# Transformer layer: grouped sliding-window attention with sinks, ternary-weight feed-forward

A Trainium2 kernel in raw Bass, and a series of changes to it. Each change is traced through the code, then its result is given.

The kernel runs one layer over `B` 8 batches of 512 rows by 256 columns: setup turns the feed-forward weights ternary, a first `Fori` does attention into `x_all`, and a second does the feed-forward into `f_out`. With `NKV` 4, `KM` 2, `KO` 8 and `KF` 8, each batch has `UNITS` 16 attention units and `JOBS` 22 jobs, transposes and products, that alternate between the two `ps_job` banks. The tensor engine multiplies float32r operands split into hi and lo parts; the scalar engine writes hi parts and exponentials, the vector engine lo parts, maxima and reciprocals, the pool engine powers and scaling, and the sync engine moves data. Every hand-over is a counting semaphore, and many of them are given a starting value by memsets of `gate` columns, so that the first waits on free buffers pass. The `setup`, `attn` and `ffn` scopes reuse the same SBUF bytes one after another, with `setup_done` and `job_free` between them.

## The inputs

The reference program's inputs, by name, type and shape:

~~~text
L0_attn_X: float32 [8, 512, 256]
L0_attn_Wq: float32 [256, 1024]
L0_attn_Wk: float32 [256, 256]
L0_attn_Wv: float32 [256, 256]
L0_attn_Wo: float32 [1024, 256]
L0_ffn_ln1_g: float32 [256]
L0_ffn_ln1_b: float32 [256]
L0_ffn_w1: float32 [1024, 256]
L0_ffn_b1: float32 [1024]
L0_ffn_ln2_g: float32 [1024]
L0_ffn_ln2_b: float32 [1024]
L0_ffn_w2: float32 [256, 1024]
L0_ffn_b2: float32 [256]
~~~

## The kernel

This version passes the check below.

~~~python
from contextlib import ExitStack
import concourse.bass as bass
from concourse import mybir
P = 128
F32 = mybir.dt.float32
F32R = mybir.dt.float32r
BF16 = mybir.dt.bfloat16
ALU = mybir.AluOpType
ACT = mybir.ActivationFunctionType
WINDOW = 64
SINK = 4
HD = 64
LN_EPS = 1e-5
MASKED = -1.0e30
TINY = 1.1754943508222875e-38
BIG = 3.0e38
def layer_kernel(nc, X, Wq, Wk, Wv, Wo, ln1_g, ln1_b, w1, b1, ln2_g, ln2_b, w2, b2, out):
    B, T, D = X.shape
    NH = Wq.shape[1] // HD
    NKV = Wk.shape[1] // HD
    REP = NH // NKV
    HID = w1.shape[0]
    NQ = T // P
    KD = D // P
    KF = HID // P
    KO = NH * HD // P
    KM = NKV * HD // P
    HALO = WINDOW + SINK
    KEYS = P + HALO
    EXT = NQ * KEYS
    HALF = EXT // 2
    UNITS = NQ * NKV
    SCALE = 1.0 / HD ** 0.5
    assert T % P == 0 and REP == 4 and NQ == 4 and KD == 2 and P == 2 * WINDOW
    x_tiles = X.rearrange("b (n p) d -> p (b n) d", p=P)
    out_tiles = out.rearrange("b (n p) d -> p (b n) d", p=P)
    ctx = ExitStack()
    with ctx:
        def sb(name, shape, dt=F32, scope=ctx):
            return scope.enter_context(nc.sbuf_tensor(name, shape, dt))
        def sem(name):
            return ctx.enter_context(nc.semaphore(name))
        x_all = sb("x_all", [P, B * NQ, D])
        wq_hi, wq_lo = (sb(f"wq_{s}", [P, KD, NH * HD], F32R) for s in ("hi", "lo"))
        wk_hi, wk_lo = (sb(f"wk_{s}", [P, KD, NKV * HD], F32R) for s in ("hi", "lo"))
        wv_hi, wv_lo = (sb(f"wv_{s}", [P, KD, NKV * HD], F32R) for s in ("hi", "lo"))
        wo_hi, wo_lo = (sb(f"wo_{s}", [P, KO, D], F32R) for s in ("hi", "lo"))
        t1T = sb("t1T", [P, KD, HID], F32R)
        t2T = sb("t2T", [P, KF, D], F32R)
        bias1 = sb("bias1", [P, HID])
        bias2 = sb("bias2", [P, D])
        g1 = sb("g1", [P, KD])
        g2 = sb("g2", [P, KF])
        lnb1 = sb("lnb1", [P, KD])
        lnb2 = sb("lnb2", [P, KF])
        mask_first = sb("mask_first", [P, P])
        mask_rest = sb("mask_rest", [P, KEYS])
        ident = sb("ident", [P, P])
        ident_bf = sb("ident_bf", [P, P], BF16)
        ones = sb("ones", [P, P])
        neg_half = sb("neg_half", [P, NQ])
        wscale = sb("wscale", [P, 2])
        winv = sb("winv", [P, 2])
        gate = sb("gate", [P, 32])
        wsum = sb("wsum", [P, 2])
        wmean = sb("wmean", [P, 2])
        setup = ExitStack()
        with setup:
            st_wq = sb("st_wq", [P, KD, NH * HD], scope=setup)
            st_wk = sb("st_wk", [P, KD, NKV * HD], scope=setup)
            st_wv = sb("st_wv", [P, KD, NKV * HD], scope=setup)
            st_wo = sb("st_wo", [P, KO, D], scope=setup)
            st_w1 = sb("st_w1", [P, KF, D], scope=setup)
            st_w2 = sb("st_w2", [P, KD, HID], scope=setup)
            pos = sb("pos", [P, KF * D], BF16, scope=setup)
            neg = sb("neg", [P, KF * D], BF16, scope=setup)
            tern = sb("tern", [P, 2, KF * D], BF16, scope=setup)
        attn = ExitStack()
        with attn:
            stats = sb("stats", [P, NQ, 6], scope=attn)
            moments = sb("moments", [P, NQ, 2], scope=attn)
            var_eps = sb("var_eps", [P, NQ], scope=attn)
            rstd = sb("rstd", [P, NQ], scope=attn)
            xt_hi, xt_lo = (sb(f"xt_{s}", [P, KD, NQ, KEYS], F32R, attn) for s in ("hi", "lo"))
            q_hi, q_lo = (sb(f"q_{s}", [P, KO, T], F32R, attn) for s in ("hi", "lo"))
            k_hi, k_lo = (sb(f"k_{s}", [P, KM, EXT], F32R, attn) for s in ("hi", "lo"))
            ks_hi, ks_lo = (sb(f"ks_{s}", [P, KM, EXT], F32R, attn) for s in ("hi", "lo"))
            v_own = sb("v_own", [P, NQ, NKV, 2, HD], scope=attn)
            v_halo = sb("v_halo", [HALO, NQ - 1, NKV, 2, HD], scope=attn)
            scores = sb("scores", [P, 2, REP, KEYS], scope=attn)
            xn = scores[:, :, :, :].rearrange("p a j k -> p (a j k)")[:, 0:NQ * D]\
                .rearrange("p (n d) -> p n d", n=NQ)
            probs = sb("probs", [P, 2, REP, KEYS], scope=attn)
            neg_max = sb("neg_max", [P, 2, REP], scope=attn)
            row_sum = sb("row_sum", [P, 2, REP], scope=attn)
            row_rec = sb("row_rec", [P, 2, REP], scope=attn)
            pt_own = sb("pt_own", [P, 2, REP * P], scope=attn)
            pt_halo = sb("pt_halo", [HALO, 2, REP * P], scope=attn)
            y_hi, y_lo = (sb(f"y_{s}", [P, KO, P], F32R, attn) for s in ("hi", "lo"))
        ffn = ExitStack()
        with ffn:
            f_stats = sb("f_stats", [P, NQ, 6], scope=ffn)
            f_moments = sb("f_moments", [P, NQ, 2], scope=ffn)
            f_var = sb("f_var", [P, NQ], scope=ffn)
            f_r1 = sb("f_r1", [P, NQ], scope=ffn)
            f_var2 = sb("f_var2", [P, NQ], scope=ffn)
            f_r2 = sb("f_r2", [P, NQ], scope=ffn)
            f_rstd = sb("f_rstd", [P, NQ], scope=ffn)
            f_xn = sb("f_xn", [P, NQ, D], scope=ffn)
            f_xb = sb("f_xb", [P, NQ, D], scope=ffn)
            f_out = sb("f_out", [P, NQ, D], scope=ffn)
            fx_hi, fx_lo = (sb(f"fx_{s}", [P, KD, T], F32R, ffn) for s in ("hi", "lo"))
            hid = sb("hid", [P, NQ, HID], scope=ffn)
            h_stats = sb("h_stats", [P, NQ, 2, 6], scope=ffn)
            h_moments = sb("h_moments", [P, NQ, 2], scope=ffn)
            h_var = sb("h_var", [P, NQ], scope=ffn)
            h_rstd = sb("h_rstd", [P, NQ], scope=ffn)
            ht_hi, ht_lo = (sb(f"ht_{s}", [P, KF, T], F32R, ffn) for s in ("hi", "lo"))
        psum = ExitStack()
        with psum:
            ps_score = [psum.enter_context(nc.psum_tensor(f"ps_score{i}", [P, 512], F32)) for i in range(2)]
            ps_job = [psum.enter_context(nc.psum_tensor(f"ps_job{i}", [P, 512], F32)) for i in range(2)]
            ps_pt_own = psum.enter_context(nc.psum_tensor("ps_pt_own", [P, 512], F32))
            ps_pt_halo = psum.enter_context(nc.psum_tensor("ps_pt_halo", [P, 512], F32))
            ps_y = [psum.enter_context(nc.psum_tensor(f"ps_y{i}", [P, 512], F32)) for i in range(2)]
        psum_ffn = ExitStack()
        with psum_ffn:
            ps_z = [psum_ffn.enter_context(nc.psum_tensor(f"ps_z{i}", [P, 1024], F32)) for i in range(2)]
            ps_t = [psum_ffn.enter_context(nc.psum_tensor(f"ps_t{i}", [P, 512], F32)) for i in range(2)]
            ps_o = [psum_ffn.enter_context(nc.psum_tensor(f"ps_o{i}", [P, 512], F32)) for i in range(2)]
        x_loaded = sem("x_loaded")
        w_loaded = [sem(f"w_loaded{i}") for i in range(4)]
        pool_consts = sem("pool_consts")
        masks_ready = sem("masks_ready")
        hi_ready = sem("hi_ready")
        sums_ready = sem("sums_ready")
        total_ready = sem("total_ready")
        dve_step = sem("dve_step")
        tern_ready = sem("tern_ready")
        tern_T = sem("tern_T")
        tT_ready = sem("tT_ready")
        bias_mm = sem("bias_mm")
        setup_done = sem("setup_done")
        dve_chain = sem("dve_chain")
        var_ready = sem("var_ready")
        rstd_ready = sem("rstd_ready")
        xn_ready = sem("xn_ready")
        job_mm = sem("job_mm")
        job_hi = sem("job_hi")
        job_free = sem("job_free")
        ext_ready = sem("ext_ready")
        k_swapped = sem("k_swapped")
        score_mm = sem("score_mm")
        score_free = sem("score_free")
        exp_done = sem("exp_done")
        rec_chain = sem("rec_chain")
        rec_ready = sem("rec_ready")
        probs_ready = sem("probs_ready")
        pt_mm = sem("pt_mm")
        pt_own_done = sem("pt_own_done")
        pt_halo_done = sem("pt_halo_done")
        y_mm = sem("y_mm")
        y_hi_done = sem("y_hi_done")
        y_free = sem("y_free")
        f_chain = sem("f_chain")
        f_pow_in = sem("f_pow_in")
        f_pow_out = sem("f_pow_out")
        f_pool = sem("f_pool")
        f_xn_ready = sem("f_xn_ready")
        t_mm = sem("t_mm")
        t_hi = sem("t_hi")
        t_free = sem("t_free")
        z_mm = sem("z_mm")
        z_free = sem("z_free")
        gelu_done = sem("gelu_done")
        hn_ready = sem("hn_ready")
        o_mm = sem("o_mm")
        o_free = sem("o_free")
        stored = sem("stored")
        JOBS = KD + 2 * KM + NQ + KO + NQ
        J_K, J_V = KD, KD + 2 * KM
        J_Q = J_V + NQ
        J_O = J_Q + KO
        assert JOBS % 2 == 0
        T_JOBS = KD + KF
        assert T_JOBS % 2 == 0
        PAIRS = 2 * UNITS
        HALOS = UNITS - NKV
        block = ctx.enter_context(nc.Block())
        @block.sync
        def _(sp):
            sp.dma_start(st_w1[:, :, :], w1.rearrange("(n p) d -> p n d", p=P)).then_inc(w_loaded[1], 16)
            sp.dma_start(st_w2[:, :, :], w2.rearrange("(n p) h -> p n h", p=P)).then_inc(w_loaded[2], 16)
            with nc.allow_non_contiguous_dma(reason="per-partition vectors of the layer norms"):
                sp.dma_start(g1[:, :], ln1_g.rearrange("(k p) -> p k", p=P)).then_inc(w_loaded[3], 16)
                sp.dma_start(lnb1[:, :], ln1_b.rearrange("(k p) -> p k", p=P)).then_inc(w_loaded[3], 16)
                sp.dma_start(g2[:, :], ln2_g.rearrange("(k p) -> p k", p=P)).then_inc(w_loaded[3], 16)
                sp.dma_start(lnb2[:, :], ln2_b.rearrange("(k p) -> p k", p=P)).then_inc(w_loaded[3], 16)
            sp.dma_start(bias1[:, :], b1.partition_broadcast(P)).then_inc(w_loaded[3], 16)
            sp.dma_start(bias2[:, :], b2.partition_broadcast(P)).then_inc(w_loaded[3], 16)
            with sp.Fori(0, B) as b:
                sp.wait_ge(x_loaded, b * 16)
                sp.dma_start(x_all[:, bass.ds(b * NQ, NQ), :], x_tiles[:, bass.ds(b * NQ, NQ), :])\
                  .then_inc(x_loaded, 16)
            with sp.Fori(0, B) as b:
                sp.wait_ge(job_free, b * JOBS + (2 + J_V))
                for src, dst in ((k_hi, ks_hi), (k_lo, ks_lo)):
                    sp.dma_start(dst[0:HD, :, :].bitcast(F32), src[HD:P, :, :].bitcast(F32)).then_inc(k_swapped, 16)
                    sp.dma_start(dst[HD:P, :, :].bitcast(F32), src[0:HD, :, :].bitcast(F32)).then_inc(k_swapped, 16)
            with sp.Fori(0, B) as c:
                sp.wait_ge(o_free, c * NQ + (2 + NQ))
                sp.dma_start(out_tiles[:, bass.ds(c * NQ, NQ), :], f_out[:, :, :]).then_inc(stored, 16)
            sp.wait_ge(stored, 16 * B)
        @block.gpsimd
        def _(pool):
            def pool_gate():
                pool.tensor_tensor(gate[:, 0:1], ones[:, 0:1], ones[:, 0:1], ALU.mult)
            n = [0]
            def link(ins):
                n[0] += 1
                ins.then_inc(pool_consts, 1)
                pool.wait_ge(pool_consts, n[0])
            pool.memset(ones[:, :], 1.0)
            pool.memset(neg_half[:, :], -0.5)
            for m in (ident, ident_bf):
                link(pool.memset(m[:, :], 0.0))
                link(pool.affine_select(out=m[:, :], in_=m[:, :], compare_op=ALU.not_equal, fill=1.0,
                                        base=0, pattern=[[-1, P]], channel_multiplier=1))
            for m in (mask_first, mask_rest):
                link(pool.memset(m[:, :], 0.0))
                link(pool.affine_select(out=m[:, 0:P], in_=m[:, 0:P], compare_op=ALU.is_ge, fill=MASKED,
                                        base=0, pattern=[[-1, P]], channel_multiplier=1))
                lo = SINK if m is mask_first else 0
                link(pool.affine_select(out=m[:, lo:P], in_=m[:, lo:P], compare_op=ALU.is_ge, fill=MASKED,
                                        base=lo + WINDOW - 1, pattern=[[1, P - lo]], channel_multiplier=-1))
            link(pool.affine_select(out=mask_rest[:, P:P + WINDOW], in_=mask_rest[:, P:P + WINDOW],
                                    compare_op=ALU.is_ge, fill=MASKED, base=-1, pattern=[[1, WINDOW]],
                                    channel_multiplier=-1))
            pool.memset(wsum[:, :], 0.0).then_inc(masks_ready, 1)
            pool.wait_ge(setup_done, 1)
            for xt in (xt_hi, xt_lo):
                for k in range(KD):
                    pool.memset(xt[:, k, 0, P:KEYS].bitcast(F32), 0.0)
            with pool.Fori(0, B) as b:
                pool.wait_ge(var_ready, b + 1)
                pool.tensor_tensor(rstd[:, :], var_eps[:, :], neg_half[:, :], ALU.pow).then_inc(rstd_ready, 1)
                pool.wait_ge(job_free, b * JOBS + (2 + KD))
                pool_gate()
                for k in range(KD):
                    for xt in (xt_hi, xt_lo):
                        pool.tensor_copy(xt[:, k, 1:NQ, P:P + WINDOW], xt[:, k, 0:NQ - 1, WINDOW:P])
                        last = pool.tensor_copy(xt[:, k, 1:NQ, P + WINDOW:KEYS],
                                                xt[:, k, 0:1, 0:SINK].to_broadcast([P, NQ - 1, SINK]))
                last.then_inc(ext_ready, 1)
                for u in range(UNITS):
                    w = P if u < NKV else KEYS
                    pool.wait_ge(rec_ready, b * UNITS + (2 + u + 1))
                    pool.tensor_tensor(probs[:, u % 2, :, 0:w], probs[:, u % 2, :, 0:w],
                                       row_rec[:, u % 2, :].unsqueeze(2).to_broadcast([P, REP, w]), ALU.mult)\
                        .then_inc(probs_ready, 1)
            with pool.Fori(0, B) as c:
                pool.wait_ge(f_pow_in, c * (2 + NQ) + 1)
                pool.tensor_tensor(f_r1[:, :], f_var[:, :], neg_half[:, :], ALU.pow).then_inc(f_pow_out, 1)
                pool.wait_ge(f_pow_in, c * (2 + NQ) + 2)
                pool.tensor_tensor(f_r2[:, :], f_var2[:, :], neg_half[:, :], ALU.pow).then_inc(f_pow_out, 1)
                pool.wait_ge(o_free, c * NQ + 2)
                pool.tensor_tensor(f_xb[:, :, :], x_all[:, bass.ds(c * NQ, NQ), :],
                                   bias2[:, :].unsqueeze(1).to_broadcast([P, NQ, D]), ALU.add)\
                    .then_inc(f_pool, 1)
                for t in range(NQ):
                    pool.wait_ge(f_pow_in, c * (2 + NQ) + (3 + t))
                    pool.tensor_tensor(h_rstd[:, t:t + 1], h_var[:, t:t + 1], neg_half[:, 0:1], ALU.pow)\
                        .then_inc(f_pow_out, 1)
                    pool.wait_ge(f_pow_out, c * (2 + NQ) + (3 + t))
                    pool_gate()
                    pool.tensor_scalar(hid[:, t, :], hid[:, t, :], h_moments[:, t, 0:1], h_rstd[:, t:t + 1],
                                       ALU.subtract, ALU.mult).then_inc(hn_ready, 1)
        @block.scalar
        def _(act):
            for dst, src in ((st_wq, Wq), (st_wk, Wk), (st_wv, Wv), (st_wo, Wo)):
                act.dma_start(dst[:, :, :], src.rearrange("(k p) n -> p k n", p=P)).then_inc(w_loaded[0], 16)
            act.wait_ge(masks_ready, 1)
            act.wait_ge(w_loaded[1], 16)
            act.activation(pos[:, :], st_w1[:, :, :].rearrange("p n d -> p (n d)"), ACT.Abs,
                           accum_out=wsum[:, 0:1]).then_inc(sums_ready, 1)
            act.wait_ge(w_loaded[2], 16)
            act.activation(neg[:, :], st_w2[:, :, :].rearrange("p n d -> p (n d)"), ACT.Abs,
                           accum_out=wsum[:, 1:2]).then_inc(sums_ready, 1)
            act.wait_ge(w_loaded[0], 64)
            for hi, src in ((wq_hi, st_wq), (wk_hi, st_wk), (wv_hi, st_wv), (wo_hi, st_wo)):
                act.activation(hi[:, :, :], src[:, :, :], ACT.Copy).then_inc(hi_ready, 1)
            act.wait_ge(setup_done, 1)
            def hi_part(b, job, dst, src, scale=1.0):
                act.wait_ge(job_mm, b * JOBS + (job + 1))
                act.activation(dst, src, ACT.Copy, scale=scale).then_inc(job_hi, 1)
            def exps(b, u):
                w = P if u < NKV else KEYS
                act.wait_ge(score_free, b * PAIRS + (2 + 2 * u + 2))
                act.wait_ge(rec_ready, b * UNITS + (u + 1))
                act.wait_ge(pt_mm, b * UNITS + (u + 1))
                for j in range(REP):
                    last = act.activation(probs[:, u % 2, j, 0:w], scores[:, u % 2, j, 0:w], ACT.Exp,
                                          bias=neg_max[:, u % 2, j:j + 1], scale=-1.0,
                                          accum_out=row_sum[:, u % 2, j:j + 1])
                last.then_inc(exp_done, 1)
            def copy_pt(b, u):
                act.wait_ge(pt_mm, b * UNITS + (2 + u + 1))
                act.wait_ge(y_mm, b * UNITS + (u + 1))
                act.activation(pt_own[:, u % 2, :], ps_pt_own[:, :], ACT.Copy).then_inc(pt_own_done, 1)
            def y_hi_part(b, u):
                qb, g = divmod(u, NKV)
                act.wait_ge(y_mm, b * UNITS + (2 + u + 1))
                if g == 0:
                    act.wait_ge(job_mm, b * JOBS + (J_O + qb if qb else 0))
                for half in range(2):
                    rows = slice(half * HD, (half + 1) * HD)
                    src = ps_y[u % 2][rows, :].rearrange("p (m h q) -> p m h q", m=2, h=2)[:, :, half, :]
                    last = act.activation(y_hi[rows, 2 * g:2 * g + 2, :], src, ACT.Copy)
                last.then_inc(y_hi_done, 1)
            with act.Fori(0, B) as b:
                for k in range(KD):
                    hi_part(b, k, xt_hi[:, k, :, 0:P], ps_job[k % 2][:, :].rearrange("p (n t) -> p n t", n=NQ))
                for i in range(2 * KM):
                    m, h = divmod(i, 2)
                    hi_part(b, J_K + i, k_hi[:, m, h * HALF:(h + 1) * HALF], ps_job[(J_K + i) % 2][:, 0:HALF])
                for m in range(KO):
                    hi_part(b, J_Q + m, q_hi[:, m, :], ps_job[(J_Q + m) % 2][:, :], scale=SCALE)
                for s in range(UNITS + 3):
                    if s < UNITS:
                        exps(b, s)
                    if 0 <= s - 2 < UNITS:
                        copy_pt(b, s - 2)
                    if 0 <= s - 3 < UNITS:
                        y_hi_part(b, s - 3)
            act.wait_ge(job_free, 2 + B * JOBS)
            with act.Fori(0, B) as c:
                def t_hi_part(job, dst, gain):
                    act.wait_ge(t_mm, c * T_JOBS + (job + 1))
                    act.activation(dst, ps_t[job % 2][:, :], ACT.Copy, scale=gain).then_inc(t_hi, 1)
                for k in range(KD):
                    t_hi_part(k, fx_hi[:, k, :], g1[:, k:k + 1])
                for t in range(NQ):
                    act.wait_ge(z_free, c * NQ + (2 + t + 1))
                    act.activation(hid[:, t, :], hid[:, t, :], ACT.Gelu).then_inc(gelu_done, 1)
                for k in range(KF):
                    t_hi_part(KD + k, ht_hi[:, k, :], g2[:, k:k + 1])
        @block.vector
        def _(dve):
            def dve_gate(i=0):
                dve.memset(gate[:, 1 + i:2 + i], 0.0)
            for i, (s, n) in enumerate(((job_free, 2), (score_free, 2), (exp_done, 2), (rec_ready, 2), (probs_ready, 2),
                         (pt_mm, 2), (pt_own_done, 1), (pt_halo_done, 1), (y_mm, 2), (y_free, 2),
                         (t_free, 2), (z_free, 2), (o_free, 2))):
                dve.memset(gate[:, 8 + i:9 + i], 0.0).then_inc(s, n)
            steps = [0]
            def link(ins):
                steps[0] += 1
                ins.then_inc(dve_step, 1)
                dve.wait_ge(dve_step, steps[0])
            dve.wait_ge(total_ready, 1)
            link(dve.tensor_scalar(wmean[:, :], ps_job[0][:, 0:2], 1.0 / (HID * D), 1e-5, ALU.mult, ALU.max))
            link(dve.reciprocal(wscale[:, :], wmean[:, :]))
            link(dve.reciprocal(winv[:, :], wscale[:, :]))
            for i, st in enumerate((st_w1, st_w2)):
                flat = st[:, :, :].rearrange("p n d -> p (n d)")
                link(dve.tensor_scalar(pos[:, :], flat, wscale[:, i:i + 1], 0.5, ALU.mult, ALU.is_gt))
                link(dve.tensor_scalar(neg[:, :], flat, wscale[:, i:i + 1], -0.5, ALU.mult, ALU.is_lt))
                dve.tensor_tensor(tern[:, i, :], pos[:, :], neg[:, :], ALU.subtract).then_inc(tern_ready, 1)
                dve.wait_ge(tern_ready, i + 1)
            for i, (lo, hi, src) in enumerate(((wq_lo, wq_hi, st_wq), (wk_lo, wk_hi, st_wk),
                                               (wv_lo, wv_hi, st_wv), (wo_lo, wo_hi, st_wo))):
                dve.wait_ge(hi_ready, i + 1)
                last = dve.tensor_tensor(lo[:, :, :], src[:, :, :], hi[:, :, :].bitcast(F32), ALU.subtract)
            for i, dst in enumerate((t1T[:, 0, :], t1T[:, 1, :],
                                     t2T[:, 0:KF // 2, :].rearrange("p k d -> p (k d)"),
                                     t2T[:, KF // 2:KF, :].rearrange("p k d -> p (k d)"))):
                dve.wait_ge(tern_T, i + 1)
                dve.tensor_copy(dst, (ps_score + ps_y)[i][:, :].bitcast(BF16)).then_inc(tT_ready, 1)
            dve.wait_ge(w_loaded[3], 96)
            dve.wait_ge(bias_mm, 1)
            for h in range(2):
                dve.scalar_tensor_tensor(out=bias1[:, 512 * h:512 * h + 512], in0=(ps_pt_own, ps_pt_halo)[h][:, :],
                                         scalar=winv[:, 0:1], in1=bias1[:, 512 * h:512 * h + 512],
                                         op0=ALU.mult, op1=ALU.add)
            dve.scalar_tensor_tensor(out=bias2[:, :], in0=ps_job[1][:, 0:D], scalar=winv[:, 1:2],
                                     in1=bias2[:, :], op0=ALU.mult, op1=ALU.add).then_inc(setup_done, 1)
            def lo_part(b, job, hi_index, dst, hi, src, scale=None):
                dve.wait_ge(job_hi, b * (KD + 2 * KM + KO) + (hi_index + 1))
                if scale is None:
                    ins = dve.tensor_tensor(dst, src, hi.bitcast(F32), ALU.subtract)
                else:
                    ins = dve.scalar_tensor_tensor(out=dst, in0=src, scalar=scale, in1=hi.bitcast(F32),
                                                   op0=ALU.mult, op1=ALU.subtract)
                ins.then_inc(job_free, 1)
            def mask_and_max(b, u):
                w = P if u < NKV else KEYS
                mask = mask_first if u < NKV else mask_rest
                dve.wait_ge(exp_done, b * UNITS + (u + 1))
                for pair in range(2):
                    dve.wait_ge(score_mm, b * PAIRS + (2 * u + pair + 1))
                    dve_gate(1 + (2 * u + pair) % 4)
                    for j in (pair, pair + 2):
                        last = dve.tensor_tensor_reduce(
                            scores[:, u % 2, j, 0:w], ps_score[pair][:, (j // 2) * 256:(j // 2) * 256 + w],
                            mask[:, 0:w], -1.0, BIG, ALU.add, ALU.min, neg_max[:, u % 2, j:j + 1])
                    last.then_inc(score_free, 1)
            def reciprocals(b, u):
                dve.wait_ge(exp_done, b * UNITS + (2 + u + 1))
                dve.wait_ge(probs_ready, b * UNITS + (u + 1))
                dve.tensor_scalar(row_rec[:, u % 2, :], row_sum[:, u % 2, :], TINY, None, ALU.max)\
                    .then_inc(rec_chain, 1)
                dve.wait_ge(rec_chain, b * UNITS + (u + 1))
                dve.reciprocal(row_rec[:, u % 2, :], row_rec[:, u % 2, :]).then_inc(rec_ready, 1)
            def copy_pt(b, u):
                dve.wait_ge(pt_mm, b * UNITS + (2 + u + 1))
                dve.wait_ge(y_mm, b * UNITS + (u + 1))
                dve.tensor_copy(pt_halo[:, u % 2, :], ps_pt_halo[0:HALO, :]).then_inc(pt_halo_done, 1)
            def y_lo_part(b, u):
                g = u % NKV
                dve.wait_ge(y_hi_done, b * UNITS + (u + 1))
                for half in range(2):
                    rows = slice(half * HD, (half + 1) * HD)
                    src = ps_y[u % 2][rows, :].rearrange("p (m h q) -> p m h q", m=2, h=2)[:, :, half, :]
                    last = dve.tensor_tensor(y_lo[rows, 2 * g:2 * g + 2, :], src,
                                             y_hi[rows, 2 * g:2 * g + 2, :].bitcast(F32), ALU.subtract)
                last.then_inc(y_free, 1)
            def add_residual(b, qb):
                dve.wait_ge(job_mm, b * JOBS + (J_O + qb + 1))
                row = x_all[:, bass.ds(b * NQ + qb, 1), :].rearrange("p o d -> p (o d)")
                dve.tensor_tensor(row, row, ps_job[(J_O + qb) % 2][:, 0:D], ALU.add).then_inc(job_free, 1)
            CHAIN = 2
            with dve.Fori(0, B) as b:
                dve.wait_ge(x_loaded, b * 16 + 16)
                for n in range(NQ):
                    row = x_all[:, bass.ds(b * NQ + n, 1), :].rearrange("p o d -> p (o d)")
                    last = dve.bn_stats(stats[:, n, :], row)
                last.then_inc(dve_chain, 1)
                dve.wait_ge(dve_chain, b * CHAIN + 1)
                dve_gate()
                for n in range(NQ):
                    last = dve.bn_aggr(moments[:, n, :], stats[:, n, :])
                last.then_inc(dve_chain, 1)
                dve.wait_ge(dve_chain, b * CHAIN + 2)
                dve.tensor_scalar(var_eps[:, :], moments[:, :, 1], LN_EPS, None, ALU.add).then_inc(var_ready, 1)
                dve.wait_ge(rstd_ready, b + 1)
                for n in range(NQ):
                    row = x_all[:, bass.ds(b * NQ + n, 1), :].rearrange("p o d -> p (o d)")
                    last = dve.tensor_scalar(xn[:, n, :], row, moments[:, n, 0:1], rstd[:, n:n + 1],
                                             ALU.subtract, ALU.mult)
                last.then_inc(xn_ready, 1)
                for k in range(KD):
                    lo_part(b, k, k, xt_lo[:, k, :, 0:P], xt_hi[:, k, :, 0:P],
                            ps_job[k % 2][:, :].rearrange("p (n t) -> p n t", n=NQ))
                for i in range(2 * KM):
                    m, h = divmod(i, 2)
                    cols = slice(h * HALF, (h + 1) * HALF)
                    lo_part(b, J_K + i, KD + i, k_lo[:, m, cols], k_hi[:, m, cols],
                            ps_job[(J_K + i) % 2][:, 0:HALF])
                for n in range(NQ):
                    dve.wait_ge(job_mm, b * JOBS + (J_V + n + 1))
                    bank = ps_job[(J_V + n) % 2]
                    own = bank[:, 0:NKV * HD].rearrange("p (g o d) -> p g o d", g=NKV, o=1)
                    ins = dve.tensor_copy(v_own[:, n, :, :, :], own.to_broadcast([P, NKV, 2, HD]))
                    if n:
                        halo = bank[0:HALO, 256:256 + NKV * HD].rearrange("p (g o d) -> p g o d", g=NKV, o=1)
                        ins = dve.tensor_copy(v_halo[:, n - 1, :, :, :], halo.to_broadcast([HALO, NKV, 2, HD]))
                    ins.then_inc(job_free, 1)
                for m in range(KO):
                    lo_part(b, J_Q + m, KD + 2 * KM + m, q_lo[:, m, :], q_hi[:, m, :],
                            ps_job[(J_Q + m) % 2][:, :], scale=SCALE)
                for s in range(UNITS + 4):
                    if s < UNITS:
                        mask_and_max(b, s)
                    if 0 <= s - 1 < UNITS:
                        reciprocals(b, s - 1)
                    if NKV <= s - 2 < UNITS:
                        copy_pt(b, s - 2)
                    if 0 <= s - 3 < UNITS:
                        y_lo_part(b, s - 3)
                    if s >= 4 and (s - 4) % NKV == NKV - 1:
                        add_residual(b, (s - 4) // NKV)
            dve.wait_ge(job_free, 2 + B * JOBS)
            F_CHAIN = 5 + 2 * NQ
            with dve.Fori(0, B) as c:
                links = [0]
                def step(ins):
                    links[0] += 1
                    ins.then_inc(f_chain, 1)
                    dve.wait_ge(f_chain, c * F_CHAIN + links[0])
                    dve_gate()
                for n in range(NQ):
                    row = x_all[:, bass.ds(c * NQ + n, 1), :].rearrange("p o d -> p (o d)")
                    last = dve.bn_stats(f_stats[:, n, :], row)
                step(last)
                for n in range(NQ):
                    last = dve.bn_aggr(f_moments[:, n, :], f_stats[:, n, :])
                step(last)
                dve.tensor_scalar(f_var[:, :], f_moments[:, :, 1], LN_EPS, None, ALU.add).then_inc(f_pow_in, 1)
                dve.wait_ge(f_pow_out, c * (2 + NQ) + 1)
                step(dve.tensor_tensor(f_var2[:, :], f_moments[:, :, 1], f_r1[:, :], ALU.mult))
                step(dve.tensor_tensor(f_var2[:, :], f_var2[:, :], f_r1[:, :], ALU.mult))
                dve.tensor_scalar(f_var2[:, :], f_var2[:, :], LN_EPS, None, ALU.add).then_inc(f_pow_in, 1)
                dve.wait_ge(f_pow_out, c * (2 + NQ) + 2)
                step(dve.tensor_tensor(f_rstd[:, :], f_r1[:, :], f_r2[:, :], ALU.mult))
                for n in range(NQ):
                    row = x_all[:, bass.ds(c * NQ + n, 1), :].rearrange("p o d -> p (o d)")
                    last = dve.tensor_scalar(f_xn[:, n, :], row, f_moments[:, n, 0:1], f_rstd[:, n:n + 1],
                                             ALU.subtract, ALU.mult)
                last.then_inc(f_xn_ready, 1)
                def t_lo_part(job, dst, hi, gain):
                    dve.wait_ge(t_hi, c * T_JOBS + (job + 1))
                    dve.scalar_tensor_tensor(out=dst, in0=ps_t[job % 2][:, :], scalar=gain, in1=hi.bitcast(F32),
                                             op0=ALU.mult, op1=ALU.subtract).then_inc(t_free, 1)
                for k in range(KD):
                    t_lo_part(k, fx_lo[:, k, :], fx_hi[:, k, :], g1[:, k:k + 1])
                def hidden(t):
                    dve.wait_ge(z_mm, c * NQ + (t + 1))
                    dve.scalar_tensor_tensor(out=hid[:, t, :], in0=ps_z[t % 2][:, :], scalar=winv[:, 0:1],
                                             in1=bias1[:, :], op0=ALU.mult, op1=ALU.add).then_inc(z_free, 1)
                def hidden_stats(t):
                    dve.wait_ge(gelu_done, c * NQ + (t + 1))
                    dve.bn_stats(h_stats[:, t, 0, :], hid[:, t, 0:512])
                    step(dve.bn_stats(h_stats[:, t, 1, :], hid[:, t, 512:1024]))
                    step(dve.bn_aggr(h_moments[:, t, :], h_stats[:, t, :, :].rearrange("p a s -> p (a s)")))
                    dve.tensor_scalar(h_var[:, t:t + 1], h_moments[:, t, 1:2], LN_EPS, None, ALU.add)\
                        .then_inc(f_pow_in, 1)
                for t in range(NQ + 1):
                    if t < NQ:
                        hidden(t)
                    if t >= 1:
                        hidden_stats(t - 1)
                for k in range(KF):
                    t_lo_part(KD + k, ht_lo[:, k, :], ht_hi[:, k, :], g2[:, k:k + 1])
                dve.wait_ge(stored, c * 16)
                dve.wait_ge(f_pool, c + 1)
                for t in range(NQ):
                    dve.wait_ge(o_mm, c * NQ + (t + 1))
                    dve.scalar_tensor_tensor(out=f_out[:, t, :], in0=ps_o[t % 2][:, 0:D], scalar=winv[:, 1:2],
                                             in1=f_xb[:, t, :], op0=ALU.mult, op1=ALU.add).then_inc(o_free, 1)
                assert links[0] == F_CHAIN
        @block.tensor
        def _(pe):
            pe.wait_ge(masks_ready, 1)
            pe.wait_ge(sums_ready, 2)
            pe.matmul(ps_job[0][:, 0:2], ones[:, :], wsum[:, :], start=True, stop=True).then_inc(total_ready, 1)
            for i in range(4):
                bank = (ps_score + ps_y)[i][:, :].bitcast(BF16)
                pe.wait_ge(tern_ready, i // 2 + 1)
                for n in range(KF):
                    if i < 2:
                        src = tern[:, 0, n * D + i * P:n * D + (i + 1) * P]
                    else:
                        k, d = (i - 2) * (KF // 2) + n // 2, n % 2
                        src = tern[:, 1, d * HID + k * P:d * HID + (k + 1) * P]
                    last = pe.transpose(bank[:, n * P:(n + 1) * P], src, ident_bf[:, :])
                last.then_inc(tern_T, 1)
            pe.wait_ge(tT_ready, 4)
            pe.wait_ge(w_loaded[3], 96)
            for h in range(2):
                for k in range(KD):
                    pe.matmul((ps_pt_own, ps_pt_halo)[h][:, :], lnb1[:, k:k + 1].to_broadcast([P, P]),
                              t1T[:, k, 512 * h:512 * h + 512].bitcast(F32), start=(k == 0), stop=(k == KD - 1))
            for k in range(KF):
                last = pe.matmul(ps_job[1][:, 0:D], lnb2[:, k:k + 1].to_broadcast([P, P]),
                                 t2T[:, k, :].bitcast(F32), start=(k == 0), stop=(k == KF - 1))
            last.then_inc(bias_mm, 1)
            pe.wait_ge(setup_done, 1)
            def split_matmul(dst, terms):
                n = len(terms)
                for i, (s_hi, s_lo, m_hi, m_lo) in enumerate(terms):
                    pe.matmul(dst, s_hi, m_hi, start=(i == 0), stop=False)
                    pe.matmul(dst, s_hi, m_lo, start=False, stop=False)
                    last = pe.matmul(dst, s_lo, m_hi, start=False, stop=(i == n - 1))
                return last
            def scores_of(b, u, pair):
                qb, g = divmod(u, NKV)
                w = P if qb == 0 else KEYS
                pe.wait_ge(score_free, b * PAIRS + (2 * u + pair + 1))
                half = pair
                for j in (pair, pair + 2):
                    rows = slice(half * HD, (half + 1) * HD)
                    kh, kl = (k_hi, k_lo) if g % 2 == half else (ks_hi, ks_lo)
                    m = (REP * g + j) // 2
                    last = split_matmul(ps_score[pair][:, (j // 2) * 256:(j // 2) * 256 + w],
                                        [(q_hi[rows, m, qb * P:(qb + 1) * P], q_lo[rows, m, qb * P:(qb + 1) * P],
                                          kh[rows, g // 2, qb * KEYS:qb * KEYS + w],
                                          kl[rows, g // 2, qb * KEYS:qb * KEYS + w])])
                last.then_inc(score_mm, 1)
            def transpose_probs(b, u):
                pe.wait_ge(probs_ready, b * UNITS + (2 + u + 1))
                pe.wait_ge(pt_own_done, b * UNITS + (u + 1))
                if u >= NKV:
                    pe.wait_ge(pt_halo_done, b * HALOS + (u - NKV + 1))
                for j in range(REP):
                    last = pe.transpose(ps_pt_own[:, j * P:(j + 1) * P], probs[:, u % 2, j, 0:P], ident[:, :])
                if u >= NKV:
                    for j in range(REP):
                        last = pe.transpose(ps_pt_halo[0:HALO, j * P:(j + 1) * P], probs[:, u % 2, j, P:KEYS],
                                            ident[:, :])
                last.then_inc(pt_mm, 1)
            def outputs_of(b, u):
                qb, g = divmod(u, NKV)
                pe.wait_ge(pt_own_done, b * UNITS + (1 + u + 1))
                if qb:
                    pe.wait_ge(pt_halo_done, b * HALOS + (1 + u - NKV + 1))
                pe.wait_ge(y_free, b * UNITS + (u + 1))
                v = v_own[:, qb, g, :, :].rearrange("p t d -> p (t d)")
                last = pe.matmul(ps_y[u % 2][:, :], v, pt_own[:, u % 2, :], start=True, stop=(qb == 0))
                if qb:
                    v = v_halo[:, qb - 1, g, :, :].rearrange("p t d -> p (t d)")
                    last = pe.matmul(ps_y[u % 2][:, :], v, pt_halo[:, u % 2, :], start=False, stop=True)
                last.then_inc(y_mm, 1)
            def output_product(b, qb):
                pe.wait_ge(y_free, b * UNITS + (2 + (qb + 1) * NKV))
                pe.wait_ge(job_free, b * JOBS + (J_O + qb + 1))
                split_matmul(ps_job[(J_O + qb) % 2][:, 0:D],
                             [(y_hi[:, k, :], y_lo[:, k, :], wo_hi[:, k, :], wo_lo[:, k, :]) for k in range(KO)])\
                    .then_inc(job_mm, 1)
            with pe.Fori(0, B) as b:
                pe.wait_ge(xn_ready, b + 1)
                for k in range(KD):
                    pe.wait_ge(job_free, b * JOBS + (k + 1))
                    for n in range(NQ):
                        last = pe.transpose(ps_job[k % 2][:, n * P:(n + 1) * P], xn[:, n, k * P:(k + 1) * P],
                                            ident[:, :])
                    last.then_inc(job_mm, 1)
                pe.wait_ge(ext_ready, b + 1)
                for i in range(2 * KM):
                    m, h = divmod(i, 2)
                    pe.wait_ge(job_free, b * JOBS + (J_K + i + 1))
                    cols = slice(h * (NQ // 2), (h + 1) * (NQ // 2))
                    split_matmul(ps_job[(J_K + i) % 2][:, 0:HALF],
                                 [(wk_hi[:, k, m * P:(m + 1) * P], wk_lo[:, k, m * P:(m + 1) * P],
                                   xt_hi[:, k, cols, :], xt_lo[:, k, cols, :]) for k in range(KD)])\
                        .then_inc(job_mm, 1)
                for n in range(NQ):
                    pe.wait_ge(job_free, b * JOBS + (J_V + n + 1))
                    bank = ps_job[(J_V + n) % 2]
                    last = split_matmul(bank[:, 0:256],
                                        [(xt_hi[:, k, n, 0:P], xt_lo[:, k, n, 0:P], wv_hi[:, k, :], wv_lo[:, k, :])
                                         for k in range(KD)])
                    if n:
                        last = split_matmul(bank[0:HALO, 256:512],
                                            [(xt_hi[:, k, n, P:KEYS], xt_lo[:, k, n, P:KEYS],
                                              wv_hi[:, k, :], wv_lo[:, k, :]) for k in range(KD)])
                    last.then_inc(job_mm, 1)
                for m in range(KO):
                    pe.wait_ge(job_free, b * JOBS + (J_Q + m + 1))
                    split_matmul(ps_job[(J_Q + m) % 2][:, :],
                                 [(wq_hi[:, k, m * P:(m + 1) * P], wq_lo[:, k, m * P:(m + 1) * P],
                                   xt_hi[:, k, :, 0:P], xt_lo[:, k, :, 0:P]) for k in range(KD)])\
                        .then_inc(job_mm, 1)
                pe.wait_ge(job_free, b * JOBS + (2 + J_O))
                pe.wait_ge(k_swapped, b * 64 + 64)
                for s in range(UNITS + 4):
                    if s < UNITS:
                        scores_of(b, s, 0)
                    if 0 <= s - 2 < UNITS:
                        transpose_probs(b, s - 2)
                    if s < UNITS:
                        scores_of(b, s, 1)
                    if 0 <= s - 3 < UNITS:
                        outputs_of(b, s - 3)
                    if s >= 4 and (s - 4) % NKV == NKV - 1:
                        output_product(b, (s - 4) // NKV)
            def ternary_matmul(dst, terms):
                n = len(terms)
                for i, (a_hi, a_lo, w) in enumerate(terms):
                    pe.matmul(dst, a_hi, w, start=(i == 0), stop=False)
                    last = pe.matmul(dst, a_lo, w, start=False, stop=(i == n - 1))
                return last
            with pe.Fori(0, B) as c:
                pe.wait_ge(f_xn_ready, c + 1)
                for k in range(KD):
                    pe.wait_ge(t_free, c * T_JOBS + (k + 1))
                    for n in range(NQ):
                        last = pe.transpose(ps_t[k % 2][:, n * P:(n + 1) * P], f_xn[:, n, k * P:(k + 1) * P],
                                            ident[:, :])
                    last.then_inc(t_mm, 1)
                pe.wait_ge(t_free, c * T_JOBS + (2 + KD))
                for t in range(NQ):
                    pe.wait_ge(z_free, c * NQ + (t + 1))
                    for h in range(2):
                        last = ternary_matmul(ps_z[t % 2][:, 512 * h:512 * h + 512],
                                              [(fx_hi[:, k, t * P:(t + 1) * P], fx_lo[:, k, t * P:(t + 1) * P],
                                                t1T[:, k, 512 * h:512 * h + 512]) for k in range(KD)])
                    last.then_inc(z_mm, 1)
                pe.wait_ge(hn_ready, c * NQ + NQ)
                for k in range(KF):
                    pe.wait_ge(t_free, c * T_JOBS + (KD + k + 1))
                    for n in range(NQ):
                        last = pe.transpose(ps_t[(KD + k) % 2][:, n * P:(n + 1) * P],
                                            hid[:, n, k * P:(k + 1) * P], ident[:, :])
                    last.then_inc(t_mm, 1)
                pe.wait_ge(t_free, c * T_JOBS + (2 + T_JOBS))
                for t in range(NQ):
                    pe.wait_ge(o_free, c * NQ + (t + 1))
                    ternary_matmul(ps_o[t % 2][:, 0:D],
                                   [(ht_hi[:, k, t * P:(t + 1) * P], ht_lo[:, k, t * P:(t + 1) * P], t2T[:, k, :])
                                    for k in range(KF)]).then_inc(o_mm, 1)
_INS = ['L0_attn_X', 'L0_attn_Wq', 'L0_attn_Wk', 'L0_attn_Wv', 'L0_attn_Wo', 'L0_ffn_ln1_g', 'L0_ffn_ln1_b',
        'L0_ffn_w1', 'L0_ffn_b1', 'L0_ffn_ln2_g', 'L0_ffn_ln2_b', 'L0_ffn_w2', 'L0_ffn_b2']
_OUTS = [((8, 512, 256), 'float32')]
def kernel(**inputs):
    import numpy as _np
    import concourse.bacc as _bacc
    from concourse import mybir as _mybir
    from concourse.bass_utils import run_bass_kernel_spmd as _run
    nc = _bacc.Bacc("TRN2", target_bir_lowering=False, num_devices=1)
    arrays, args = {}, []
    for name in _INS:
        a = _np.ascontiguousarray(inputs[name])
        arrays[f"in_{name}_dram"] = a
        args.append(nc.dram_tensor(f"in_{name}_dram", a.shape, _mybir.dt.from_np(a.dtype), kind="ExternalInput").ap())
    for i, (shape, dtype) in enumerate(_OUTS):
        dt = _mybir.dt.from_np(_np.dtype(dtype))
        args.append(nc.dram_tensor(f"out_{i}_dram", shape, dt, kind="ExternalOutput").ap())
    layer_kernel(nc, *args)
    r = _run(nc, [arrays], core_ids=[0])
    return r.results[0]["out_0_dram"]
~~~

## The check

Each version is built for the chip and then run in the instruction-level simulator with its race detector on. The run must end, and the outputs must be finite and agree with the reference within bounds. A version can fail by a data race (a PSUM bank conflict among them), a semaphore race, a deadlock, NaN or inf, wrong values, a read of memory that it has not written, or a refusal by the build. The simulator fills memory that was never written with NaN and refuses most reads of bytes that still belong to an earlier tile.

## Change 1, to the kernel above

~~~diff
--- before.py
+++ after.py
@@ -199,7 +199,7 @@
             sp.dma_start(bias1[:, :], b1.partition_broadcast(P)).then_inc(w_loaded[3], 16)
             sp.dma_start(bias2[:, :], b2.partition_broadcast(P)).then_inc(w_loaded[3], 16)
             with sp.Fori(0, B) as b:
-                sp.wait_ge(x_loaded, b * 16)
+                sp.wait_ge(x_loaded, b * 16 + 16)
                 sp.dma_start(x_all[:, bass.ds(b * NQ, NQ), :], x_tiles[:, bass.ds(b * NQ, NQ), :])\
                   .then_inc(x_loaded, 16)
             with sp.Fori(0, B) as b:
@@ -210,7 +210,7 @@
             with sp.Fori(0, B) as c:
                 sp.wait_ge(o_free, c * NQ + (2 + NQ))
                 sp.dma_start(out_tiles[:, bass.ds(c * NQ, NQ), :], f_out[:, :, :]).then_inc(stored, 16)
-            sp.wait_ge(stored, 16 * B)
+            sp.wait_ge(stored, 16 + 16 * B)
         @block.gpsimd
         def _(pool):
             def pool_gate():
@@ -311,7 +311,7 @@
                 qb, g = divmod(u, NKV)
                 act.wait_ge(y_mm, b * UNITS + (2 + u + 1))
                 if g == 0:
-                    act.wait_ge(job_mm, b * JOBS + (J_O + qb if qb else 0))
+                    act.wait_ge(job_mm, b * JOBS + (J_O + qb))
                 for half in range(2):
                     rows = slice(half * HD, (half + 1) * HD)
                     src = ps_y[u % 2][rows, :].rearrange("p (m h q) -> p m h q", m=2, h=2)[:, :, half, :]
@@ -350,7 +350,7 @@
                 dve.memset(gate[:, 1 + i:2 + i], 0.0)
             for i, (s, n) in enumerate(((job_free, 2), (score_free, 2), (exp_done, 2), (rec_ready, 2), (probs_ready, 2),
                          (pt_mm, 2), (pt_own_done, 1), (pt_halo_done, 1), (y_mm, 2), (y_free, 2),
-                         (t_free, 2), (z_free, 2), (o_free, 2))):
+                         (t_free, 2), (z_free, 2), (o_free, 2), (x_loaded, 16), (stored, 16))):
                 dve.memset(gate[:, 8 + i:9 + i], 0.0).then_inc(s, n)
             steps = [0]
             def link(ins):
@@ -430,7 +430,7 @@
                 dve.tensor_tensor(row, row, ps_job[(J_O + qb) % 2][:, 0:D], ALU.add).then_inc(job_free, 1)
             CHAIN = 2
             with dve.Fori(0, B) as b:
-                dve.wait_ge(x_loaded, b * 16 + 16)
+                dve.wait_ge(x_loaded, b * 16 + 32)
                 for n in range(NQ):
                     row = x_all[:, bass.ds(b * NQ + n, 1), :].rearrange("p o d -> p (o d)")
                     last = dve.bn_stats(stats[:, n, :], row)
@@ -531,7 +531,7 @@
                         hidden_stats(t - 1)
                 for k in range(KF):
                     t_lo_part(KD + k, ht_lo[:, k, :], ht_hi[:, k, :], g2[:, k:k + 1])
-                dve.wait_ge(stored, c * 16)
+                dve.wait_ge(stored, c * 16 + 16)
                 dve.wait_ge(f_pool, c + 1)
                 for t in range(NQ):
                     dve.wait_ge(o_mm, c * NQ + (t + 1))
~~~

The change has the vector engine add 16 to `x_loaded` and `stored` at the start, raises the waits on both by 16, and drops the zero case from the `job_mm` wait in `y_hi_part`. Two things are to be checked: whether every wait on `x_loaded` and `stored` still stands for the DMA it guards, and whether the `job_mm` wait at `qb` 0 can always be met.

The vector engine's start loop now also adds 16 to `x_loaded` and 16 to `stored`, through memsets of `gate` columns 21 and 22 of 32, with no wait before them. The load of batch `b` waits for `b * 16 + 16`: the starting 16 plus all `b` earlier loads, so one load is in flight at a time. `dve.wait_ge(x_loaded, b * 16 + 32)` needs load `b` itself. On `stored`, `c * 16 + 16` is the starting 16 plus the `c` earlier output DMAs, and 16 + 16 * 8 = 144 is the sum of every increment. Each wait still names the full count of its DMA.

The tensor engine raises `job_mm` by 2, 4, 4 and 8, together 18, before a batch's first `scores_of`, and `J_O` is 18. Those jobs wait for parts that the scalar and vector engines issue ahead of their step loops. `y_hi` is read by `y_lo_part`, which feeds no job up to 18 of the batch, and by `output_product`, jobs 19 to 22. The count `b * 22 + 18` is therefore reached without the batch's own `y_hi`, and it includes all 22 jobs of each earlier batch.

Verdict: it passes the check.

Result: the version passed the check.

## Change 2, to the kernel above

~~~diff
--- before.py
+++ after.py
@@ -245,7 +245,7 @@
                 pool.wait_ge(var_ready, b + 1)
                 pool.tensor_tensor(rstd[:, :], var_eps[:, :], neg_half[:, :], ALU.pow).then_inc(rstd_ready, 1)
                 pool.wait_ge(job_free, b * JOBS + (2 + KD))
-                pool_gate()
+                pool.wait_ge(masks_ready, 1)
                 for k in range(KD):
                     for xt in (xt_hi, xt_lo):
                         pool.tensor_copy(xt[:, k, 1:NQ, P:P + WINDOW], xt[:, k, 0:NQ - 1, WINDOW:P])
@@ -255,9 +255,11 @@
                 for u in range(UNITS):
                     w = P if u < NKV else KEYS
                     pool.wait_ge(rec_ready, b * UNITS + (2 + u + 1))
-                    pool.tensor_tensor(probs[:, u % 2, :, 0:w], probs[:, u % 2, :, 0:w],
-                                       row_rec[:, u % 2, :].unsqueeze(2).to_broadcast([P, REP, w]), ALU.mult)\
-                        .then_inc(probs_ready, 1)
+                    pool.wait_ge(masks_ready, 1)
+                    for j in range(REP):
+                        last = pool.tensor_scalar(probs[:, u % 2, j, 0:w], probs[:, u % 2, j, 0:w],
+                                                  row_rec[:, u % 2, j:j + 1], None, ALU.mult)
+                    last.then_inc(probs_ready, 1)
             with pool.Fori(0, B) as c:
                 pool.wait_ge(f_pow_in, c * (2 + NQ) + 1)
                 pool.tensor_tensor(f_r1[:, :], f_var[:, :], neg_half[:, :], ALU.pow).then_inc(f_pow_out, 1)
~~~

The change replaces one `pool_gate()` with a wait on `masks_ready` and splits the scaling of `probs` into `REP` `tensor_scalar` instructions, each taking a column of `row_rec`. Two things are to be checked: whether each `tensor_scalar` reads `row_rec` only after the `rec_ready` wait is met, and whether the copies within `xt_hi` and `xt_lo` start only after the `job_free` wait is met.

`reciprocals` ends in `.then_inc(rec_ready, 1)`, and `rec_ready` starts at 2, so `b * UNITS + (2 + u + 1)` stands for unit `u`'s own reciprocal. That wait precedes all four `tensor_scalar` instructions, and the Trainium skill's PSUM page states that the GpSimd queue is strict FIFO. Columns `j` 0 to 3 cover the same `REP` by `w` elements as the single instruction did. `probs_ready` still rises once per unit, on `j` 3, which each core reaches after its shares of the first three. `reciprocals` of unit `u + 2` waits for that increment before it overwrites `row_rec[:, u % 2, :]`.

The `job_free` wait, `b * JOBS + (2 + KD)`, counts the starting 2, 22 per earlier batch and this batch's two `lo_part` jobs, each of which follows its `job_hi`. `masks_ready` was raised before `setup_done`, so the added wait is met and changes no order. The copies stand behind both waits. They read columns 0 to 3 and 64 to 127 and write 128 to 195, whose earlier readers are among the 22 counted jobs.

Verdict: it passes the check.

Result: the version passed the check.

## Change 3, on top of change 1

~~~diff
--- before.py
+++ after.py
@@ -7,6 +7,7 @@
 BF16 = mybir.dt.bfloat16
 ALU = mybir.AluOpType
 ACT = mybir.ActivationFunctionType
+AX_X = mybir.AxisListType.X
 WINDOW = 64
 SINK = 4
 HD = 64
@@ -72,6 +73,12 @@
             st_wo = sb("st_wo", [P, KO, D], scope=setup)
             st_w1 = sb("st_w1", [P, KF, D], scope=setup)
             st_w2 = sb("st_w2", [P, KD, HID], scope=setup)
+            abs_w = sb("abs_w", [P, 2, KF * D], scope=setup)
+            abs_64 = sb("abs_64", [P, 2, 64], scope=setup)
+            abs_8 = sb("abs_8", [P, 2, 8], scope=setup)
+            tot_row = sb("tot_row", [2, 8], scope=setup)
+            tot = sb("tot", [2, 1], scope=setup)
+            tot_diag = sb("tot_diag", [2, 2], scope=setup)
             pos = sb("pos", [P, KF * D], BF16, scope=setup)
             neg = sb("neg", [P, KF * D], BF16, scope=setup)
             tern = sb("tern", [P, 2, KF * D], BF16, scope=setup)
@@ -133,6 +140,7 @@
         pool_consts = sem("pool_consts")
         masks_ready = sem("masks_ready")
         hi_ready = sem("hi_ready")
+        abs_ready = sem("abs_ready")
         sums_ready = sem("sums_ready")
         total_ready = sem("total_ready")
         dve_step = sem("dve_step")
@@ -279,13 +287,10 @@
         def _(act):
             for dst, src in ((st_wq, Wq), (st_wk, Wk), (st_wv, Wv), (st_wo, Wo)):
                 act.dma_start(dst[:, :, :], src.rearrange("(k p) n -> p k n", p=P)).then_inc(w_loaded[0], 16)
-            act.wait_ge(masks_ready, 1)
             act.wait_ge(w_loaded[1], 16)
-            act.activation(pos[:, :], st_w1[:, :, :].rearrange("p n d -> p (n d)"), ACT.Abs,
-                           accum_out=wsum[:, 0:1]).then_inc(sums_ready, 1)
+            act.activation(abs_w[:, 0, :], st_w1[:, :, :].rearrange("p n d -> p (n d)"), ACT.Abs).then_inc(abs_ready, 1)
             act.wait_ge(w_loaded[2], 16)
-            act.activation(neg[:, :], st_w2[:, :, :].rearrange("p n d -> p (n d)"), ACT.Abs,
-                           accum_out=wsum[:, 1:2]).then_inc(sums_ready, 1)
+            act.activation(abs_w[:, 1, :], st_w2[:, :, :].rearrange("p n d -> p (n d)"), ACT.Abs).then_inc(abs_ready, 1)
             act.wait_ge(w_loaded[0], 64)
             for hi, src in ((wq_hi, st_wq), (wk_hi, st_wk), (wv_hi, st_wv), (wo_hi, st_wo)):
                 act.activation(hi[:, :, :], src[:, :, :], ACT.Copy).then_inc(hi_ready, 1)
@@ -357,7 +362,16 @@
                 steps[0] += 1
                 ins.then_inc(dve_step, 1)
                 dve.wait_ge(dve_step, steps[0])
+            dve.wait_ge(masks_ready, 1)
+            dve.wait_ge(abs_ready, 2)
+            link(dve.tensor_reduce(abs_64[:, :, :], abs_w[:, :, :].rearrange("p w (a c) -> p w a c", a=64), AX_X, ALU.add))
+            link(dve.tensor_reduce(abs_8[:, :, :], abs_64[:, :, :].rearrange("p w (a c) -> p w a c", a=8), AX_X, ALU.add))
+            dve.tensor_reduce(wsum[:, :], abs_8[:, :, :], AX_X, ALU.add).then_inc(sums_ready, 1)
             dve.wait_ge(total_ready, 1)
+            link(dve.tensor_reduce(tot_row[:, :], ps_job[0][0:2, 0:P].rearrange("w (a c) -> w a c", a=8), AX_X, ALU.add))
+            link(dve.tensor_reduce(tot[:, :], tot_row[:, :], AX_X, ALU.add))
+            dve.tensor_scalar(tot_diag[:, :], ident[0:2, 0:2], tot[:, 0:1], None, ALU.mult).then_inc(sums_ready, 1)
+            dve.wait_ge(total_ready, 2)
             link(dve.tensor_scalar(wmean[:, :], ps_job[0][:, 0:2], 1.0 / (HID * D), 1e-5, ALU.mult, ALU.max))
             link(dve.reciprocal(wscale[:, :], wmean[:, :]))
             link(dve.reciprocal(winv[:, :], wscale[:, :]))
@@ -541,8 +555,10 @@
         @block.tensor
         def _(pe):
             pe.wait_ge(masks_ready, 1)
+            pe.wait_ge(sums_ready, 1)
+            pe.transpose(ps_job[0][0:2, 0:P], wsum[:, :], ident[:, :]).then_inc(total_ready, 1)
             pe.wait_ge(sums_ready, 2)
-            pe.matmul(ps_job[0][:, 0:2], ones[:, :], wsum[:, :], start=True, stop=True).then_inc(total_ready, 1)
+            pe.matmul(ps_job[0][:, 0:2], ones[0:2, :], tot_diag[:, :], start=True, stop=True).then_inc(total_ready, 1)
             for i in range(4):
                 bank = (ps_score + ps_y)[i][:, :].bitcast(BF16)
                 pe.wait_ge(tern_ready, i // 2 + 1)
~~~

The change sums the absolute weights with vector reductions, a transpose of `wsum` and a two-row matmul, in place of `accum_out` and a ones matmul over 128 partitions. Two things are to be checked: whether `sums_ready` and `total_ready` order every write and read of `wsum` and `ps_job[0]`, and whether `tot_diag` holds finished totals that the matmul broadcasts to the right columns.

The pool's memset of `wsum` raises `masks_ready`, for which the vector engine waits before its first reduction. `abs_ready` 2 says that both halves of `abs_w` are written. Two linked reductions follow, and the third writes both columns of `wsum` and raises `sums_ready` to 1. The tensor engine then transposes into `ps_job[0][0:2, 0:P]` and raises `total_ready` to 1. The vector engine's read of that bank is closed by `link` before `tot_diag` raises `sums_ready` to 2; only then does the matmul overwrite columns 0 and 1. The `wmean` read waits for `total_ready` 2. Each write and read of both buffers is ordered.

The sums run from 2048 to 64 to 8 to 1 on each partition, then from 128 to 8 to 1 on each row, every step finished before the next. `tot` holds the w1 total in row 0 and the w2 total in row 1. `ident[0:2, 0:2]` times `tot` is diagonal, so `ones[0:2, :]` puts the w1 total in column 0 and the w2 total in column 1 on all 128 partitions, the columns that `wscale[:, i:i + 1]` uses.

Verdict: it passes the check.

Result: the version passed the check.

## Change 4, on top of change 3

~~~diff
--- before.py
+++ after.py
@@ -244,7 +244,7 @@
             link(pool.affine_select(out=mask_rest[:, P:P + WINDOW], in_=mask_rest[:, P:P + WINDOW],
                                     compare_op=ALU.is_ge, fill=MASKED, base=-1, pattern=[[1, WINDOW]],
                                     channel_multiplier=-1))
-            pool.memset(wsum[:, :], 0.0).then_inc(masks_ready, 1)
+            pool.memset(gate[:, 31:32], 0.0).then_inc(masks_ready, 1)
             pool.wait_ge(setup_done, 1)
             for xt in (xt_hi, xt_lo):
                 for k in range(KD):
~~~

The change makes the pool instruction that signals `masks_ready` clear column 31 of `gate` instead of `wsum`. Two things are to be checked: whether every element of `wsum` is written before the transpose on the tensor engine reads it, and whether `masks_ready` still stands for finished constants and masks while column 31 of `gate` has no other user.

`dve.tensor_reduce(wsum[:, :], abs_8[:, :, :], AX_X, ALU.add)` takes a 128 by 2 by 8 input and writes all 128 by 2 elements of `wsum`. It overwrites its output and adds to nothing held there, so the old zeros entered no result. Its increment brings `sums_ready` to 1, and `pe.wait_ge(sums_ready, 1)` stands before the transpose, which is the only reader of `wsum`. Every element is written before it is read.

The pool links 11 instructions: 2 each for `ident` and `ident_bf`, 3 for `mask_first` and 4 for `mask_rest`. Each is waited for through `pool_consts`, so the last memset is issued after `pool_consts` 11. The memsets of `ones` and `neg_half` stand ahead on the same in-order queue. `masks_ready` 1 still means finished constants for the tensor engine, and a finished `ident` for `tot_diag`. In `gate`, `pool_gate` uses column 0, `dve_gate` columns 1 to 5, and the start loop's 15 semaphores columns 8 to 22. Column 31 of the 32 has no other user.

Verdict: it passes the check.

Result: the version passed the check.

## Change 5, on top of change 3

~~~diff
--- before.py
+++ after.py
@@ -244,7 +244,7 @@
             link(pool.affine_select(out=mask_rest[:, P:P + WINDOW], in_=mask_rest[:, P:P + WINDOW],
                                     compare_op=ALU.is_ge, fill=MASKED, base=-1, pattern=[[1, WINDOW]],
                                     channel_multiplier=-1))
-            pool.memset(wsum[:, :], 0.0).then_inc(masks_ready, 1)
+            pool.memset(gate[:, 31:32], 0.0).then_inc(masks_ready, 1)
             pool.wait_ge(setup_done, 1)
             for xt in (xt_hi, xt_lo):
                 for k in range(KD):
@@ -316,7 +316,7 @@
                 qb, g = divmod(u, NKV)
                 act.wait_ge(y_mm, b * UNITS + (2 + u + 1))
                 if g == 0:
-                    act.wait_ge(job_mm, b * JOBS + (J_O + qb))
+                    act.wait_ge(job_mm, b * JOBS + (J_O + qb if qb else 0))
                 for half in range(2):
                     rows = slice(half * HD, (half + 1) * HD)
                     src = ps_y[u % 2][rows, :].rearrange("p (m h q) -> p m h q", m=2, h=2)[:, :, half, :]
~~~

The change moves the pool memset that signals `masks_ready` from `wsum` to a column of `gate`, and lets `y_hi_part` wait only for `b * JOBS` on `job_mm` when `qb` is 0. Two things are to be checked: whether `wsum` is fully written before its transpose, and whether `y_hi` is rewritten at `qb` 0 only after the preceding batch's last `output_product` has read it.

The third reduction of the vector engine, from `abs_8`, writes all 128 by 2 elements of `wsum` and raises `sums_ready` to 1. The tensor engine waits for that 1 before its transpose, the only reader. The pool's memset now clears `gate` column 31, while `gate` is otherwise used in columns 0 to 5 and 8 to 22; it still follows 11 linked instructions, so `masks_ready` still covers `ident`. `wsum` is complete at its transpose without the memset.

`J_O + qb if qb else 0` evaluates to 0 at `qb` 0, so the wait is for `b * 22`. A batch raises `job_mm` 18 times before its attention loop and 4 times in `output_product`, so count `b * 22` includes `output_product(b - 1, 3)`. Its increment sits on its last matmul, and the Trainium skill's tensor engine page states that matmuls complete in program order. That product also waited for `y_free`, so the reads by `y_lo_part` precede it, and all reads of the earlier `y_hi` are over by then. At `b` 0 there is no earlier reader. Groups `g` 1 to 3 follow on the same in-order scalar queue, and `qb` 1 to 3 wait for `18 + qb`, which covers the preceding block's product.

Verdict: it passes the check.

Result: the version passed the check.

## Change 6, on top of change 1

~~~diff
--- before.py
+++ after.py
@@ -210,7 +210,7 @@
             with sp.Fori(0, B) as c:
                 sp.wait_ge(o_free, c * NQ + (2 + NQ))
                 sp.dma_start(out_tiles[:, bass.ds(c * NQ, NQ), :], f_out[:, :, :]).then_inc(stored, 16)
-            sp.wait_ge(stored, 16 + 16 * B)
+            sp.wait_ge(stored, 16 * B)
         @block.gpsimd
         def _(pool):
             def pool_gate():
~~~

The change lowers the sync engine's last wait on `stored` from `16 + 16 * B` to `16 * B`. Two things are to be checked: whether that wait is met only after all `B` output DMAs have landed, given every increment that `stored` receives, and whether the vector engine's wait on `stored` still keeps `f_out` intact until the preceding output DMA has read it.

`stored` receives 16 from the vector engine's start loop and 16 from each of the 8 output DMAs, 144 in all. The sync engine's last wait asks for 16 * 8 = 128, and the starting 16 plus seven DMAs make 16 + 112 = 128. In batch 7 the vector engine itself waits for `c * 16 + 16`, which is 128, before it writes `f_out`; its four `o_free` increments then release the eighth DMA. So `stored` stands at 128 when that DMA is issued, and `sp.wait_ge(stored, 16 * B)` behind it passes at once. The vector engine's highest wait is the same 128. No engine is ordered after the rise to 144, and the program can end while the last batch's output is still in flight.

At the second place, `c * 16 + 16` is the starting 16 plus the `c` earlier DMAs, and DMA `c` is issued only after that batch's own writes. `f_out` stays intact. The fault lies at the end alone: nothing shows that batch 7 has landed in `out`.

Verdict: it fails with a semaphore race.

Result: the version failed with a semaphore race.

~~~text
SemaphoreRace: The program ends on core 0 but no engine of the core is ordered after these semaphore increments. Wait for each on core 0 before the program ends (a plain Pool drain also waits for Pool's own DMAs):
  semaphore $151 stored: SP (I-115) (incremented it to 144)
~~~

## Change 7, on top of change 1

~~~diff
--- before.py
+++ after.py
@@ -531,7 +531,7 @@
                         hidden_stats(t - 1)
                 for k in range(KF):
                     t_lo_part(KD + k, ht_lo[:, k, :], ht_hi[:, k, :], g2[:, k:k + 1])
-                dve.wait_ge(stored, c * 16 + 16)
+                dve.wait_ge(stored, c * 16)
                 dve.wait_ge(f_pool, c + 1)
                 for t in range(NQ):
                     dve.wait_ge(o_mm, c * NQ + (t + 1))
~~~

The change lowers the vector engine's wait on `stored` before it writes `f_out` from `c * 16 + 16` to `c * 16`. Two things are to be checked: whether the sync engine's final wait on `stored` still covers every output DMA, and whether `f_out` is rewritten for batch `c` only after the output DMA of the preceding batch has read it, given every increment of `stored`.

`stored` receives 16 from the vector engine's start loop and 16 from each of 8 output DMAs. The sync engine's final wait asks for `16 + 16 * B`, which is 144, the sum of all of them. It is met only when every DMA has put in its full 16, so the end of the program is covered.

The output DMA of batch 0 reads all of `f_out` and raises `stored` from 16 to 32. In batch 1 the vector engine waits for `c * 16`, which is 16, and the start loop alone supplied that. Its two waits between that one and the first write are `f_pool`, raised by the pool, and `o_mm`, raised by the tensor engine; neither follows the completion of an output DMA. The Trainium skill's DMA page states that only the full increment shows a transfer to be done. The `scalar_tensor_tensor` that writes `f_out[:, 0, :]` in batch 1 is thus not ordered after the read of the same bytes for batch 0. `f_out` has one copy, so batch 0's rows can be replaced before they leave.

Verdict: it fails with a data race.

Result: the version failed with a data race.

~~~text
RaceCondition: Single-core race (core 0)
WRITE(f_out) without proper synchronization with prior op READ(f_out) that updates stored to 32, but this WRITE only waited on stored >= 0. The prior op is SDMA packets on HWDGE queue of SP (qSPDynamicHW) engines 0,1,2,3,4,5,6,7,8,9,10,11,12,13,14,15 (#48 on engine 0).
Prior Instruction I-115 :  SP DMACopy out=[dt.float32@out_0_dram_set:R[SP_tmp_113][[256, 128], [32768, 4], [1, 256]], R64[SP_bcreg1_lo:SP_bcreg1_hi]] in=[dt.float32@f_out_set:[[1024, 128], [256, 4], [1, 256]], R64[SP_bcreg1_lo:SP_bcreg1_hi]] queue=qSPDynamicHW mode=Copy oob_is_err=True cce_op=AluOpType.bypass single_packet=False ant_dge_precooked=True  update:S[stored]+=16
[cut]
~~~
